# A change to a kernel

A Trainium2 kernel in raw Bass. Each change is traced through the code before it is run; then its result is given, and at the end why.

## The inputs

From the reference program:

~~~python
kernel_name = 'mk_audio_tower_d1_tok_audfeat512_r4_6a5901'
~~~

The reference program's inputs, by name, type and shape:

~~~text
x: float32 [64, 750, 32]
L0_tok_W: float32 [128, 512]
L0_tok_b: float32 [128]
L0_attn_w_qkv: float32 [1536, 128]
L0_attn_reattn_w: float32 [8, 8]
L0_attn_ln_g: float32 [8]
L0_attn_ln_b: float32 [8]
L0_attn_w_out: float32 [128, 512]
L0_attn_b_out: float32 [128]
L0_ffn_gate_w: float32 [8, 128]
L0_ffn_w1: float32 [8, 128, 128]
L0_ffn_b1: float32 [8, 128]
L0_ffn_w2: float32 [8, 128, 128]
L0_ffn_b2: float32 [8, 128]
L0_ffn_sw1: float32 [128, 128]
L0_ffn_sb1: float32 [128]
L0_ffn_sw2: float32 [128, 128]
L0_ffn_sb2: float32 [128]
~~~

## The kernel

This version passes the check below. Parts that the changes do not touch are left out, as marked.

~~~python
from contextlib import ExitStack
import numpy as np
import concourse.bass as bass
from concourse import mybir
F32 = mybir.dt.float32
F32R = mybir.dt.float32r
ALU = mybir.AluOpType
ACT = mybir.ActivationFunctionType
AX_X = mybir.AxisListType.X
B, T, C = 64, 750, 32
PATCH, STRIDE = 16, 8
D = 128
N = (T - PATCH) // STRIDE + 1
HEADS, DH = 8, 64
E = 8
SLOTS = 4
# ... lines 17 to 23 stand in the diff
CHUNKS = 6
STARTS = [0, 15, 30, 46, 61, 76]
HALF = CHUNKS // 2
LN_EPS = 1e-5
# ... lines 28 to 34 stand in the diff
WP = TILES * R
PLACE = (0, 3, 1, 2)
V_TILES = {"V0": (0, 0), "V2": (1, 2), "V3": (2, 3)}
V_READ = {0: [("V2", 1)], 1: [("V3", 1)], 2: [("V0", 1)], 3: [("V0", 1), ("V2", 0), ("V3", 0)]}
SPLIT_SLOT = 1
def table_columns():
    widths = [("ident", 128), ("vecT", 12), ("gate", E), ("ln_g", HEADS), ("ln_b", HEADS // 2), ("diag16", IC),
              ("mixw", HEADS), ("b2", 128), ("rev", TILES * E)]
# ... lines 43 to 47 left out
TABLE, TABLE_WIDTH = table_columns()
EARLY = TABLE["diag16"][0]
ROWS_CT = (COPIES - 1) * COPY + E
BEHIND = {"dots": 0, "max": 0, "exa": 0, "exb": 0, "inv": 0, "mix": 1, "sq": 1, "rstd": 1, "scale": 1,
          "av": 2, "ev": 2}
STEPS = [
    ("dots", 0), ("max", 0), ("av", 0), ("ev", 0), ("mix", 0), ("exa", 0), "Z5", "Z3", "Z2", ("sq", 0), ("exb", 0),
    "Z6", ("inv", 0), "XE", ("dots", 1), ("rstd", 0), ("max", 1), ("scale", 0), "Z8", "Z0", "Z1", ("exa", 1), "XO",
    ("mix", 1), ("exb", 1), ("av", 1), ("inv", 1), ("dots", 2), ("sq", 1), ("ev", 1), ("max", 2), "H0", "Z7", "OP",
# ... lines 57 to 73 stand in the diff
WIDE = tuple(f"T{e}" for e in range(E))
UNITS = ("H0", "H1",)
NBANK = 3
BANK = {step: n % NBANK for n, step in enumerate(FILLS)}
LAYOUT = ("prepT", "prepB", "pA0", "pA1", "prepW", "prepX", "prepO", "pM", "pD", "prepE", "prepG")
SPLIT_STEPS = ("prepT", "pA0", "pA1", "prepW", "prepO")
RAW_SPLITS = ("prepT", "prepW", "prepO")
# ... lines 81 to 87 stand in the diff
    return not isinstance(n, int) or 0 <= n < count
def present(step, G):
    if step in WIDE:
        return True
    if step in LAYOUT:
        return isinstance(G, int) and G in (FIRST, 0)
    if isinstance(step, tuple):
        kind, s = step
        return exists(SLOTS * G + s - BEHIND[kind], B)
    return exists(G + LAG[step], NG)
ORDER_0 = [
    ("dots", 0), ("max", 0), ("exa", 0), ("exb", 0), ("inv", 0), "XE", "XO", "shift", "V3", ("dots", 1), ("max", 1),
    ("mix", 1), ("exa", 1), ("sq", 1), ("exb", 1), "TK", ("rstd", 1), ("inv", 1), ("dots", 2), ("max", 2),
    ("exa", 2), ("scale", 1), "V2", "TH", "NH", ("exb", 2), ("mix", 2), ("sq", 2), ("av", 2), ("dots", 3),
    ("inv", 2), ("ev", 2), "TX", ("rstd", 2), ("max", 3), ("scale", 2), "Y6", "Y0", "Y5", ("exa", 3), "Y2",
    ("mix", 3), "XS", "Y7", ("av", 3), ("sq", 3), ("exb", 3), ("ev", 3), "Y4", "Y1", "Y3", ("rstd", 3), "V0",
    ("inv", 3), ("scale", 3), "prepG", "BS",
]
ORDERS_END = [[
    ("dots", 0), ("mix", 0), ("max", 0), "Z5", ("sq", 0), "Z2", "Z4", "Z0", ("exa", 0), ("av", 0), ("exb", 0),
    ("inv", 0), ("ev", 0), ("dots", 1), ("rstd", 0), ("scale", 0), "Z6", "Z1", ("av", 1), ("max", 1), ("mix", 1),
# ... lines 109 to 121 stand in the diff
        return ORDER_0
    if isinstance(G, int) and G >= LAST - len(ORDERS_END):
        return ORDERS_END[G - LAST]
    return STEPS
def first_hidden(G):
    return next((step for step in order(G) if step[0] == "Z"), None)
def first_scored(G):
    steps = SETUP if isinstance(G, int) and G == FIRST else order(G)
    return next((step for step in steps if step in SCORED), None)
def last_expert(G):
    return [step for step in order(G) if step in EXPERTS][-1]
SETUP = [
    "XE", "XO", "prepT", "prepW", "TK", "TH", "prepO", "NH", "pA0", "pA1", "TX", "pM", "Y7", "Y4", "Y3", "Y1",
    "prepB", "Y6", "Y0", "XS", "Y5", "Y2", "pD", "prepX", "prepE", "V0", "BS",
]
def nth(step, steps):
    return [other for other in SETUP if other in steps].index(step) + 1
def layout_banks():
    last_use = {bank: -1 for bank in range(NBANK)}
    chosen = {}
    for n, step in enumerate(SETUP):
        if step in BANK:
            last_use[BANK[step]] = n
        elif step in LAYOUT and not step.startswith("prep"):
# ... lines 146 to 150 left out
def fills_before(step, G, more=0):
    if step in LAYOUT or (isinstance(G, int) and G == FIRST):
# ... lines 153 to 165 left out
def audio_tower(nc, x, tables, tok_raw, qk_raw, wv_raw, wo_raw, w1_raw, w2_raw, weights_dram, out):
    with ExitStack() as ctx:
        def sb(name, shape, dt=F32):
            return ctx.enter_context(nc.sbuf_tensor(name, shape, dt))
        def split(name, shape):
            return sb(name + "_hi", shape, F32R), sb(name + "_lo", shape, F32R)
        def sem(name):
            return ctx.enter_context(nc.semaphore(name))
# ... lines 174 to 178 left out
        def column(name, rows=128):
            first, count = TABLE[name]
            return table[0:rows, first:first + count]
        ident = column("ident")
# ... lines 183 to 198 left out
        woT_split = split("woT_split", [128, 4, 128])
        wvT = split("wvT", [128, 4, 128])
        A = split("A", [128, HEADS, 128])
        M = sb("M", [128, 128])
        w2_sb = sb("w2_sb", [128, E + 1, 128])
        w2_split = split("w2_split", [128, 2 * len(UNITS), 128])
        w1_split = split("w1_split", [128, E + 1, 128])
        gate_both = sb("gate_both", [128, 2 * E], F32R)
        gateT = gate_both[:, 0:E], gate_both[:, E:2 * E]
        b1_diag = sb("b1_diag", [128, E, 128])
# ... lines 209 to 219 stand in the diff
        vare = [sb(f"vare{k}", [R, TILES]) for k in range(2)]
        rstd = [sb(f"rstd{k}", [R, TILES]) for k in range(2)]
        xn = [sb(f"xn{k}", [R, TILES, 128]) for k in range(2)]
        xT = sb("xT", [128, W])
        xT_split = split("xT_split", [128, WP])
        xV = split("xV", [128, TILES, R])
        xsum = sb("xsum", [128, SLOTS])
        bias = sb("bias", [128, SLOTS])
        bias_old = sb("bias_old", [128, SLOTS])
        yT = sb("yT", [128, 2 * SLOTS, HALF, HEADS, IC])
# ... lines 230 to 235 left out
        sq = sb("sq", [N, CHUNKS, HEADS, IC])
# ... lines 237 to 252 left out
        hot2 = sb("hot2", [R, TILES, E])
        top = sb("top", [R, 8, TILES])
        combine = sb("combine", [R, TILES, 128])
        combT = sb("combT", [128, W], F32R)
        flat = sb("flat", [E, W])
        spread = sb("spread", [128, E, W])
        act1 = sb("act1", [128, E + 1, W])
        act1_split = split("act1_split", [128, E + 1, W])
        def blocks(buffer, first, count):
            flat = buffer.rearrange("p e w -> p (e w)")
# ... lines 263 to 269 stand in the diff
        rest_loaded = sem("rest_loaded")
        tok_loaded = sem("tok_loaded")
        v_rows_loaded = sem("v_rows_loaded")
# ... lines 273 to 277 left out
        x_loaded = sem("x_loaded")
        stored = sem("stored")
# ... lines 280 to 306 left out
        mv_ready = [sem(f"mv_ready{k}") for k in range(2)]
        vare_ready = [sem(f"vare_ready{k}") for k in range(2)]
        rstd_ready = [sem(f"rstd_ready{k}") for k in range(2)]
# ... lines 310 to 315 stand in the diff
        units_ready = sem("units_ready")
        shifted = sem("shifted")
        held = sem("held")
# ... lines 319 to 332 left out
        def at_least(eng, s, value):
            if isinstance(value, int) and value <= 0:
                return
            eng.wait_ge(s, value)
        def wait_filled(eng, step, G=0):
            at_least(eng, filled[BANK[step]], fills_before(step, G, 1))
        def wait_emptied(eng, step, G=0):
            if step in LAYOUT or present(step, G):
                at_least(eng, emptied[BANK[step]], fills_before(step, G, 1))
        def wait_free(eng, step, G=0):
            at_least(eng, emptied[BANK[step]], fills_before(step, G))
        def wait_read(eng, G, earlier, step=None):
# ... lines 345 to 349 left out
            for other, back in earlier:
                if present(other, G - back):
                    place = (position(other, back), back, other)
                    last[BANK[other]] = max(last.get(BANK[other], place), place)
            for _, back, other in last.values():
                if other == step:
                    wait_free(eng, step, G)
                else:
                    wait_emptied(eng, other, G - back)
        def chunked(ps):
# ... lines 360 to 367 stand in the diff
            return ap.rearrange("p (k m) -> p k m", k=4)
        def weight_parts(step):
            (hi, lo), pick_heads, scale = {
                "prepT": (tokT, slice(0, 4), 1.0), "prepW": (wvT, slice(0, 4), 1.0),
                "prepO": (woT_split, slice(0, 4), 1.0),
                "pA0": (A, slice(0, HEADS, 2), DH ** -0.5), "pA1": (A, slice(1, HEADS, 2), DH ** -0.5)}[step]
            raw = {"prepT": tok_sb, "prepW": wv_g, "prepO": wo_sb}
            value = raw[step] if step in raw else by4(bank(step)[:, :])
            return hi[:, pick_heads, :], lo[:, pick_heads, :], scale, value
        def low_units(eng, step, G):
# ... lines 378 to 380 left out
            eng.wait_ge(units_high, len(UNITS) * (G + LAG[step]) + before + 1)
            hi, lo = [m[:, two, :] for m in act1_split]
            eng.tensor_tensor(lo, act1[:, two, :], hi.bitcast(F32), ALU.subtract).then_inc(units_ready, 1)
# ... lines 384 to 390 left out
        def run(eng, do, prepare=None):
            def iteration(G):
                for step in order(G):
# ... lines 394 to 396 left out
                    elif present(step, G):
                        do(step, G)
            for step in SETUP:
                if step not in LAYOUT:
                    do(step, FIRST)
                elif prepare:
                    prepare(step)
            for G in range(FIRST + 1, END):
# ... lines 405 to 420 stand in the diff
            sp.dma_start(qkv[:, 0:8, :], qk_raw[:, 0:8, :]).then_inc(qkv_loaded, 16)
            sp.dma_start(wv_sb, wv_raw).then_inc(wv_loaded, 16)
            sp.dma_start(table[:, EARLY:], tables[:, EARLY:]).then_inc(rest_loaded, 16)
            sp.dma_start(wo_sb, wo_raw).then_inc(wo_loaded, 16)
            sp.dma_start(qkv[:, 8:12, :], qk_raw[:, 8:12, :]).then_inc(v_rows_loaded, 16)
            sp.dma_start(w1_sb, w1_raw).then_inc(experts_loaded, 16)
# ... lines 427 to 433 stand in the diff
                    sp.wait_ge(weights_flat, g + 1)
                    sp.dma_start(weights_dram, flat[:, :]).then_inc(weights_stored, 16)
                    sp.wait_ge(weights_stored, 16 * g + 16)
# ... lines 437 to 450 stand in the diff
                wait_free(pe, step, G)
                return bank(step)
            def transposes(step, G, pieces):
                for o, i, d in pieces:
                    last = pe.transpose(o, i, d)
                last.then_inc(filled[BANK[step]], 1)
            def keep_busy(step, G):
                count = KEEP_BUSY.get((G, step), 0) if isinstance(G, int) else 0
                if count:
                    if G == FIRST:
                        pe.wait_ge(still_tile, 1)
                        tile = act1_split[0]
                    else:
                        pe.wait_ge(exp_ready, B)
# ... lines 465 to 468 left out
            def prepare(step):
# ... lines 470 to 482 left out
                if step in ("pA0", "pA1"):
                    half = int(step[2])
                    rows = slice(DH * half, DH * half + DH)
                    for k in range(4):
                        last = pe.matmul(columns[k], qkv[rows, k, :], qkv[rows, 4 + k, :], start=True, stop=True)
                    last.then_inc(filled[BANK[step]], 1)
                elif step == "pD":
# ... lines 490 to 492 left out
                    last.then_inc(filled[BANK["pD"]], 1)
                else:
                    for k in range(4):
                        last = pe.matmul(ps[:, 0:128], qkv[:, 8 + k, :], woTb[:, k, :], start=(k == 0), stop=(k == 3))
                    last.then_inc(filled[BANK["pM"]], 1)
            def attention(kind, b, s):
                if kind == "dots":
# ... lines 500 to 504 left out
                    for c in range(CHUNKS):
                        o = NS * (c % HALF)
                        rows = yT[:, 2 * PLACE[s] + c // HALF, c % HALF, :, :].rearrange("p h i -> p (h i)")
# ... lines 508 to 531 left out
            def do(step, G):
                keep_busy(step, G)
                if isinstance(step, tuple):
                    kind, s = step
# ... lines 536 to 544 left out
                if step in WIDE:
                    to, n = wide(step)
                    if n == 1:
                        pe.wait_ge(exp_ready, B)
                        pe.wait_ge(aT_ready, B)
                        pe.wait_ge(oT_ready, B)
                    products(to[:, 0:W], [w[:, int(step[1]), :] for w in w1_split], [m[:, 0:W] for m in x2T])\
                        .then_inc(wide_filled, 1)
                    return
                g = G + LAG[step]
                if isinstance(G, int) and G == FIRST:
                    for weight in {"Y0": ["pA0", "pA1"], "BS": ["pM"]}.get(step, []):
# ... lines 557 to 566 stand in the diff
                    if isinstance(G, int):
                        pe.wait_ge(split_ready, len(RAW_SPLITS))
                    pe.wait_ge(oT_ready, SLOTS * g + SLOTS)
                if FILL_BUSY.get(step, 0) and 0 <= g and G < LAST - 2:
                    wait_free(pe, step, G)
                    columns = w1_split[0][:, 0:4, :].rearrange("p e w -> p (e w)")
                    for _ in range(FILL_BUSY[step]):
                        pe.matmul(bank(step)[:, 0:W], columns[:, 0:128], columns[:, 0:W], start=True, stop=True)
                if step == "CT":
                    pe.wait_ge(route, N_ROUTE * (g + 1))
# ... lines 577 to 583 stand in the diff
                    "TX2": [("TH2", 0)],
                    first_scored(G): [("TX", 0)],
                    "V0": [("TX", 0)],
# ... lines 587 to 604 stand in the diff
                    src = hT_tiles if step == "TH" else h2T_tiles
                    transposes(step, G, [(ps[:, R * t:R * t + R], src[:, R * t:R * t + R], ident)
                                         for t in range(TILES)])
                elif step in ("TX", "TX2"):
                    src = xn[step == "TX2"]
                    transposes(step, G, [(ps[:, R * t:R * t + R], src[:, t, :], ident) for t in range(TILES)])
                elif step[0] == "Y" and step != "YF":
                    products(ps[:, 0:W], [a[:, int(step[1]), :] for a in A], [m[:, 0:W] for m in xT_split])\
                        .then_inc(done, 1)
                elif step[0] == "V":
# ... lines 615 to 618 left out
                elif step == "BS":
                    pe.matmul(ps[:, 0:SLOTS], M[:, :], xsum[:, :], start=True, stop=True).then_inc(done, 1)
# ... lines 621 to 637 left out
                elif step == "YF":
# ... lines 639 to 649 left out
                    else:
                        halved_experts = EXPERTS[0:2 * len(UNITS)]
                        for other in [other for other in order(G) if other in EXPERTS + (f"Z{E}",)]:
                            e = int(other[1])
                            if other not in halved_experts:
                                wait_emptied(pe, other, G)
                                pe.matmul(ps[:, 0:W], w2_sb[:, e, :], act1[:, e, :], start=False, stop=False)
                        units = [unit for unit in order(G) if unit in UNITS]
                        for ahead, unit in enumerate(units):
                            pe.wait_ge(units_ready, len(UNITS) * g + ahead + 1)
                            for e in (2 * int(unit[1]), 2 * int(unit[1]) + 1):
                                last = products(ps[:, 0:W], [w[:, e, :] for w in w2_split],
# ... lines 662 to 670 stand in the diff
            def empty(step, G, dst, src, **kw):
                wait_filled(act, step, G)
                act.activation(dst, src, kw.pop("func", ACT.Copy), **kw).then_inc(emptied[BANK[step]], 1)
            def softmax_exp(b, s, half):
                if half == 0:
                    act.wait_ge(max_ready, b + 1)
                    at_least(act, probs_ready, b - 1)
                for c in range(HALF * half, HALF * half + HALF):
                    o = NS * (c % HALF)
# ... lines 680 to 688 left out
            def attention_rstd(b):
# ... lines 690 to 694 left out
                act.activation(arstd[:, :, :], lnvar[:, :, :], ACT.Exp, scale=-0.5).then_inc(arstd_ready, 1)
            act.preload_act_table_set("natural_log_exp_and_others")
            act.wait_ge(pool_consts, 1)
            act.wait_ge(table_loaded, 16)
            def prepare(step):
                if step in SPLIT_STEPS:
                    hi, _, scale, value = weight_parts(step)
# ... lines 702 to 709 left out
                    act.activation(hi, value, ACT.Copy, scale=scale).then_inc(weight_high, 1)
            def do(step, G):
                if isinstance(step, tuple):
                    kind, s = step
# ... lines 714 to 716 left out
                    if kind == "ev":
                        act.wait_ge(av_ready, b + 1)
                        act.activation(oT[0][:, :, PLACE[(s - 2) % SLOTS], :], values(), ACT.Copy).then_inc(oT_high, 1)
# ... lines 720 to 727 left out
                if step == "R2":
                    act.wait_ge(route, N_ROUTE * g + 2)
                    act.activation(exl[:, :, :], shift_l[:, :, :], ACT.Exp).then_inc(exl_ready, 1)
                if step[0] == "H":
# ... lines 732 to 734 left out
                    if step == [other for other in order(G) if other in UNITS][0]:
                        at_least(act, units_ready, len(UNITS) * g)
                        if present("YF", G - 1):
# ... lines 738 to 751 stand in the diff
                elif step == "TX":
                    wait_filled(act, step, G)
                    act.activation(xT_split[0][:, 0:W], ps[:, 0:W], ACT.Copy).then_inc(high_ready[0], 1)
                elif step == "TX2":
                    wait_filled(act, step, G)
                    act.activation(x2T[0][:, 0:W], ps[:, 0:W], ACT.Copy).then_inc(high_ready[1], 1)
                elif step == "CT":
                    wait_filled(act, step, G)
                    act.activation(flat[:, :], ps[0:E, 0:W], ACT.Copy).then_inc(weights_flat, 1)
                    act.activation(combT[0:ROWS_CT, :], ps[0:ROWS_CT, 0:W], ACT.Copy).then_inc(high_ready[2], 1)
                elif step in ("Y0", "Y2", "Y4", "Y6"):
                    empty(step, G, yT[:, :, :, int(step[1]), :], chunked(ps))
                elif step in ("V0", "V2", "V3"):
                    tile, slot = V_TILES[step]
                    rows = min(COPY, N - COPY * tile)
                    wait_filled(act, step, G)
                    act.activation(v_sb[:, slot, :], ps[0:N, :], ACT.Copy)
                    act.activation(v_sb[COPY * tile:COPY * tile + rows, SPLIT_SLOT, :], ps[NS:NS + rows, :], ACT.Copy)\
                       .then_inc(emptied[BANK[step]], 1)
                elif step == f"Z{E}":
                    at_least(act, units_ready, len(UNITS) * (min(g, NG - 2) if isinstance(g, int) else g))
# ... lines 773 to 781 stand in the diff
            dve.memset(act1_split[0][:, 0:1, :].bitcast(F32), 0.0).then_inc(still_tile, 1)
            def empty(step, G, dst, src):
                wait_filled(dve, step, G)
                dve.tensor_copy(dst, src).then_inc(emptied[BANK[step]], 1)
            dve.wait_ge(pool_consts, 1)
            dve.wait_ge(table_loaded, 16)
            steps = [0]
            def halves(hi, lo, value):
                dve.tensor_copy(hi, value).then_inc(halved, 1)
# ... lines 791 to 793 left out
            def prepare(step):
# ... lines 795 to 804 left out
                if step in SPLIT_STEPS:
                    hi, lo, scale, value = weight_parts(step)
# ... lines 807 to 809 left out
                    last.then_inc(split_ready if step in RAW_SPLITS else emptied[BANK[step]], 1)
# ... lines 811 to 819 left out
                if step == "pM":
                    wait_filled(dve, "pM")
                    dve.tensor_copy(M[:, :], bank("pM")[:, 0:128]).then_inc(emptied[BANK["pM"]], 1)
                if step == "prepX":
# ... lines 824 to 827 left out
                    dve.wait_ge(prep, 2)
                    dve.tensor_scalar(mixc[:, :], mixw, mixmean[:, 1:2], None, ALU.subtract).then_inc(prep, 1)
                    dve.wait_ge(prep, 3)
                    dve.tensor_tensor(mixk[:, :, :], diag16.unsqueeze(1).broadcast_to([128, HEADS, IC]),
                                      mixc[:, :].unsqueeze(2).broadcast_to([128, HEADS, IC]), ALU.mult)\
                       .then_inc(mixk_ready, 1)
                if step == "prepE":
                    dve.wait_ge(rest_loaded, 16)
                    wait_filled(dve, "pD")
                    low = slice((COPIES - 1) * COPY, (COPIES - 1) * COPY + E)
                    for r in range(COPIES):
                        rows = slice(COPY * r, COPY * r + E)
                        last = dve.tensor_tensor(b2_sb[rows, :], bank("pD")[rows, 0:128], b2_sb[rows, :], ALU.add)
                    last.then_inc(emptied[BANK["pD"]], 1)
                    wait_emptied(dve, "pD")
                    for r in range(COPIES):
                        rows = slice(COPY * r, COPY * r + E)
                        last = dve.tensor_copy(b2_all[rows, :], b2_sb[rows, :])
# ... lines 846 to 862 left out
            def norm_apply(k, step, G):
# ... lines 864 to 869 left out
                last.then_inc(emptied[BANK[step]], 1)
            def routing(step, G):
# ... lines 872 to 879 left out
                if step == "RT":
                    wait_filled(dve, "RT", G)
                    sums = bank("RT")[:, 0:2 * TILES * E].rearrange("p (t r e) -> p t e r", t=TILES, r=2)
                    dve.tensor_reduce(logit[:, :, :], sums, AX_X, ALU.add).then_inc(emptied[BANK["RT"]], 1)
                    wait_emptied(dve, "RT", G)
# ... lines 885 to 899 left out
                else:
# ... lines 901 to 908 left out
                    rows = combine[:, :, 0:COPIES * COPY].rearrange("p t (r e) -> p t r e", r=COPIES)[:, :, :, 0:E]
# ... lines 910 to 923 left out
            def scale_mixed(b, s):
# ... lines 925 to 928 left out
                scale = arstd[:, :, :].rearrange("p (a c) i -> p a c i", a=2)
# ... lines 930 to 939 left out
            def do(step, G):
                if isinstance(step, tuple):
                    kind, s = step
                    b = SLOTS * G + s - BEHIND[kind]
                    if kind == "max":
                        scores_max(b)
                    if kind == "inv":
                        invert_sums(b, s)
                    if kind == "scale":
                        scale_mixed(b, s)
                    if kind == "ev":
                        dve.wait_ge(oT_high, b + 1)
# ... lines 952 to 957 stand in the diff
                    dve.wait_ge(xT_ready, G + LAG[step] + 1)
                    dve.tensor_reduce(xsum[:, :], xT[:, 0:W].rearrange("p (s n) -> p s n", n=N), AX_X, ALU.add)\
                       .then_inc(xsum_ready, 1)
                if step in ("NH", "NH2"):
                    k = int(step == "NH2")
                    norm_apply(k, ("TH", "TH2")[k], G)
                if step in NO_FILL:
                    return
                if step in WIDE:
                    e = int(step[1])
                    ps, n = wide(step)
                    dve.wait_ge(weights_spread[e // 2], 16 * NG)
                    dve.wait_ge(wide_filled, n)
                    dve.scalar_tensor_tensor(out=act1[:, e, :], in0=ps[:, 0:W], scalar=b1_neg[:, e:e + 1],
                                             in1=spread[:, e, :], op0=ALU.max, op1=ALU.mult).then_inc(wide_emptied, 1)
                    return
                g = G + LAG[step]
# ... lines 975 to 985 stand in the diff
                    at_least(dve, held, g)
                    at_least(dve, shifted, G)
                    wait_filled(dve, step, G)
                    for s in range(SLOTS):
                        last = dve.scalar_tensor_tensor(out=h2T[:, s, :], in0=ps[:, N * s:N * s + N],
                                                        scalar=bias_old[:, s:s + 1], in1=hT_old[:, s, :],
                                                        op0=ALU.add, op1=ALU.add)
                    last.then_inc(emptied[BANK[step]], 1)
                elif step in ("TX", "TX2"):
                    hi, lo = xT_split if step == "TX" else x2T
                    dve.wait_ge(high_ready[int(step == "TX2")], g + 1)
                    dve.tensor_tensor(lo[:, 0:W], ps[:, 0:W], hi[:, 0:W].bitcast(F32), ALU.subtract)\
                       .then_inc(emptied[BANK[step]], 1)
                elif step == "BS":
                    at_least(dve, shifted, G + 1)
                    wait_filled(dve, step, G)
                    dve.tensor_scalar(bias[:, :], ps[:, 0:SLOTS], vecT[:, 11:12], None, ALU.add)\
                       .then_inc(emptied[BANK[step]], 1)
                elif step == "CT":
                    dve.wait_ge(high_ready[2], g + 1)
                    low = combT[COPY:COPY + E, :]
                    dve.tensor_tensor(low, ps[COPY:COPY + E, 0:W], low.bitcast(F32), ALU.subtract)\
                       .then_inc(emptied[BANK[step]], 1)
                elif step in EXPERTS:
                    e = int(step[1])
                    experts = [other for other in order(G) if other in EXPERTS + WIDE]
                    if step == experts[0]:
                        at_least(dve, units_ready, len(UNITS) * (min(g, NG - 2) if isinstance(g, int) else g))
                    if step == [other for other in experts if int(other[1]) // 2 == e // 2][0]:
                        dve.wait_ge(weights_spread[e // 2], 16 * g + 16)
                    wait_filled(dve, step, G)
                    dve.scalar_tensor_tensor(out=act1[:, e, :], in0=ps[:, 0:W], scalar=b1_neg[:, e:e + 1],
# ... lines 1018 to 1031 stand in the diff
            for tile in xV:
                pool.memset(tile[:, :, N:NS].bitcast(F32), 0.0)
            pool.memset(minus_half[:, :], -0.5)
# ... lines 1035 to 1041 left out
            def halve(parts, raw, n):
                hi, lo = parts
                pool.tensor_scalar(hi[:, :, :], raw, 1.0, 0.0, ALU.mult, ALU.add).then_inc(experts_high, 1)
# ... lines 1045 to 1053 left out
            def do(step, G):
                if isinstance(step, tuple):
                    kind, s = step
# ... lines 1057 to 1063 left out
                    if kind == "sq":
                        pool.wait_ge(sq_ready, b + 1)
                        pool.tensor_tensor(sum4[:, :, :, :], sq[:, :, 0:4, :], sq[:, :, 4:8, :], ALU.add)\
# ... lines 1067 to 1069 left out
                            .then_inc(tree2, 1)
                        pool.wait_ge(tree2, b + 1)
                        at_least(pool, lnvar_ready, b)
# ... lines 1073 to 1078 stand in the diff
                    at_least(pool, xsum_ready, g)
                    hi, lo = [m[:, :].bitcast(F32) for m in xT_split]
                    pool.tensor_tensor(xT[:, 0:W], hi[:, 0:W], lo[:, 0:W], ALU.add).then_inc(xT_ready, 1)
                    for packed, part in zip(xV, (hi, lo)):
                        whole = part[:, 0:TILES * N].rearrange("p (t n) -> p t n", n=N)
                        thirds = part[:, TILES * N:TILES * N + NS].rearrange("p (t n) -> p t n", n=COPY)
                        pool.tensor_copy(packed[:, :, 0:N], whole)
                        last = pool.tensor_copy(packed[:, :, NS:NS + COPY], thirds)
# ... lines 1087 to 1089 left out
                if step == "hold":
                    g = G + LAG[step]
                    wait_emptied(pool, "OP", G)
                    if present("YF", G):
                        wait_emptied(pool, "YF", G)
                    pool.tensor_tensor(still[:, :], ones[:, :], ones[:, :], ALU.mult)
                    pool.tensor_copy(h2T_held[:, :, :], h2T[:, :, :]).then_inc(held, 1)
# ... lines 1097 to 1105 left out
                if step == "shift":
                    wait_read(pool, G, [("OP", 0), ("TK", 1), ("BS", 1)])
                    pool.tensor_tensor(bias_old[:, :], bias[:, :], ones[:, :], ALU.mult)
                    pool.tensor_copy(hT_old[:, :, :], hT[:, :, :]).then_inc(shifted, 1)
            run(pool, do, prepare)
def layouts(inputs):
    x, tok_W, tok_b, w_qkv, reattn_w, ln_g, ln_b, w_out, b_out, gate_w, w1, b1, w2, b2, sw1, sb1, sw2, sb2 = [
        np.asarray(inputs[name]) for name in _INS]
    def chunks(w):
        return w.reshape(-1, 128, w.shape[1]).transpose(1, 0, 2)
    tables = np.zeros((128, TABLE_WIDTH), np.float32)
    for name, value in [
            ("ident", np.eye(128)),
            ("vecT", np.concatenate([b1, sb1[None], sb2[None], tok_b[None], b_out[None]]).T),
            ("gate", gate_w.T),
            ("ln_g", np.broadcast_to(ln_g, (128, HEADS))),
            ("ln_b", np.repeat(ln_b.reshape(4, 2).T, DH, axis=0)),
            ("diag16", np.tile(np.eye(IC), (HEADS, 1))),
            ("mixw", np.repeat(reattn_w, IC, axis=0)),
            ("rev", np.broadcast_to(np.tile(np.arange(E, 0, -1), TILES), (128, TILES * E)))]:
        first, count = TABLE[name]
        tables[:, first:first + count] = value
# ... lines 1128 to 1135 stand in the diff
_INS = ['x', 'L0_tok_W', 'L0_tok_b', 'L0_attn_w_qkv', 'L0_attn_reattn_w', 'L0_attn_ln_g', 'L0_attn_ln_b',
        'L0_attn_w_out', 'L0_attn_b_out', 'L0_ffn_gate_w', 'L0_ffn_w1', 'L0_ffn_b1', 'L0_ffn_w2', 'L0_ffn_b2',
        'L0_ffn_sw1', 'L0_ffn_sb1', 'L0_ffn_sw2', 'L0_ffn_sb2']
def kernel(**inputs):
    import concourse.bacc as _bacc
    from concourse.bass_utils import run_bass_kernel_spmd as _run
    nc = _bacc.Bacc("TRN2", target_bir_lowering=False, num_devices=1)
# ... lines 1143 to 1149 stand in the diff
~~~

## The check

Each version is built for the chip and then run in the instruction-level simulator with its race detector on. The run must end, and the outputs must be finite and agree with the reference within bounds. A version can fail by a data race, a semaphore race, a deadlock, NaN or inf, wrong values, a read of memory that it has not written, or a refusal by the build. The simulator fills memory that was never written with NaN and refuses most reads of bytes that still belong to an earlier tile.

## Change 1, to the kernel above

~~~diff
--- before.py
+++ after.py
@@ -17,7 +17,6 @@
 NG = B // SLOTS
 W = SLOTS * N
 NS = 96
-PAIRS = STRIDE * C
 NP2 = N + 1
 KT = PATCH * C // D
 IC = 16
@@ -28,7 +27,6 @@
 N_ROUTE = 18
 ROUTED = {"RT": 2, "R2": 12, "R3": N_ROUTE}
 COPY = 32
-SPREAD_ROWS = 80
 COPIES = 3
 TILES = 3
 R = 128
@@ -57,17 +55,17 @@
     ("rstd", 1), ("scale", 1), "shift", "H1", "TK", "TH2", "Z4", ("exa", 2), "TH", ("mix", 2), ("av", 2), "NH2",
     "NH", ("exb", 2), ("dots", 3), "TX2", ("sq", 2), ("max", 3), "V2", ("exa", 3), ("inv", 2), "RT", "R2",
     ("rstd", 2), "V3", "R3", ("scale", 2), "YF", "TX", "CT", ("ev", 2), ("mix", 3), "XS", "Y6", "Y5", "Y3",
-    ("sq", 3), "Y2", "hold", ("exb", 3), "Y1", ("inv", 3), "OT", ("av", 3), ("ev", 3), "Y4", ("rstd", 3), "Y7",
+    ("sq", 3), "Y2", "hold", ("exb", 3), "Y1", ("inv", 3), ("av", 3), ("ev", 3), "Y4", ("rstd", 3), "Y7",
     ("scale", 3), "Y0", "V0", "BS",
 ]
 LAG = {"XE": 1, "XO": 1, "TK": 1, "TH": 1, "NH": 1, "TX": 1, "BS": 1, "V0": 1, "V2": 0, "V3": 0,
-       "OP": -1, "TH2": -1, "NH2": -1, "TX2": -1, "RT": -1, "R2": -1, "R3": -1, "CT": -1, "hold": -1, "YF": -2, "OT": -2,
+       "OP": -1, "TH2": -1, "NH2": -1, "TX2": -1, "RT": -1, "R2": -1, "R3": -1, "CT": -1, "hold": -1, "YF": -2,
        "shift": 0}
 LAG.update({f"Y{h}": 1 for h in range(HEADS)})
 LAG.update({f"Z{e}": -2 for e in range(E + 1)})
 LAG.update({f"H{k}": -2 for k in range(E // 2 + 1)})
 LAG["XS"] = 1
-NO_FILL = ("shift", "hold", "NH", "NH2", "R2", "R3", "XS", "H0", "H1", "H2", "H3", "H4")
+NO_FILL = ("XE", "XO", "shift", "hold", "NH", "NH2", "R2", "R3", "XS", "H0", "H1", "H2", "H3", "H4")
 FILLS = [step for step in STEPS if isinstance(step, str) and step not in NO_FILL]
 SCORED = tuple(f"Y{h}" for h in range(HEADS))
 EXPERTS = tuple(f"Z{e}" for e in range(E))
@@ -81,7 +79,7 @@
 FIRST, STEADY, END = -1, 2, NG - 2
 LAST = NG + 2
 DIRECT = LAST - 2
-KEEP_BUSY = {(FIRST, "XE"): 13, (FIRST, "TK"): 10, (FIRST, "TX"): 13, (LAST - 2, ("mix", 0)): 8, (LAST - 2, "TH2"): 4,
+KEEP_BUSY = {(FIRST, "XE"): 13, (FIRST, "TK"): 8, (FIRST, "TX"): 13, (LAST - 2, ("mix", 0)): 8, (LAST - 2, "TH2"): 4,
              (LAST - 2, "TX2"): 15, (LAST - 2, "RT"): 6}
 FILL_BUSY = {"CT": 2}
 def exists(n, count):
@@ -109,13 +107,13 @@
     ("ev", 1), ("exa", 1), ("sq", 1), ("exb", 1), "Z7", ("inv", 1), "H0", "OP", ("dots", 2), ("max", 2), ("rstd", 1),
     "Z8", ("scale", 1), ("exa", 2), "TH2", "Z3", ("exb", 2), "NH2", ("av", 2), "H1", ("mix", 2), ("dots", 3),
     ("max", 3), ("ev", 2), ("sq", 2), "TX2", ("inv", 2), ("exa", 3), "RT", "V3", ("exb", 3), "R2", ("rstd", 2), "R3",
-    ("scale", 2), "YF", "shift", "CT", ("mix", 3), ("sq", 3), "V2", "OT", ("inv", 3), ("rstd", 3), ("av", 3), "hold",
+    ("scale", 2), "YF", "shift", "CT", ("mix", 3), ("sq", 3), "V2", ("inv", 3), ("rstd", 3), ("av", 3), "hold",
     ("scale", 3), ("ev", 3),
 ], [
     "Z8", ("mix", 0), ("sq", 0), ("av", 0), ("ev", 0), "Z5", "Z1", "Z0", ("rstd", 0), ("scale", 0), "Z4", "Z6",
-    ("av", 1), ("ev", 1), "Z7", "OP", "Z2", "TH2", "Z3", "NH2", "TX2", "RT", "R2", "R3", "YF", "CT", "OT", "hold",
+    ("av", 1), ("ev", 1), "Z7", "OP", "Z2", "TH2", "Z3", "NH2", "TX2", "RT", "R2", "R3", "YF", "CT", "hold",
 ], [
-    "Z8", "Z0", "Z1", "Z2", "T3", "T4", "T5", "T6", "T7", "YF", "OT",
+    "Z8", "Z0", "Z1", "Z2", "T3", "T4", "T5", "T6", "T7", "YF",
 ]]
 def order(G):
     if isinstance(G, int) and G == 0:
@@ -209,11 +207,11 @@
         b1_neg = sb("b1_neg", [128, E])
         still = sb("still", [128, SLOTS])
         b2_all = sb("b2_all", [128, 128], F32R)
-        xin = sb("xin", [NP2, SLOTS, PAIRS])
-        xe = split("xe", [128, SLOTS, NP2])
-        xo = split("xo", [128, SLOTS, NP2])
-        hT_tiles, h2T_tiles, fT_tiles = [sb(name, [128, WP]) for name in ("hT", "h2T", "fT")]
-        hT, h2T, fT = [m[:, 0:W].rearrange("p (s n) -> p s n", n=N) for m in (hT_tiles, h2T_tiles, fT_tiles)]
+        xin = sb("xin", [128, 2, SLOTS, NP2])
+        xs = split("xs", [128, 2, SLOTS, NP2])
+        hT_tiles, h2T_tiles = [sb(name, [128, WP]) for name in ("hT", "h2T")]
+        hT, h2T = [m[:, 0:W].rearrange("p (s n) -> p s n", n=N) for m in (hT_tiles, h2T_tiles)]
+        fT = sb("fT", [128, W])
         hT_old = sb("hT_old", [128, SLOTS, N])
         stats = [sb(f"stats{k}", [R, TILES, 6]) for k in range(2)]
         mv = [sb(f"mv{k}", [R, TILES, 2]) for k in range(2)]
@@ -263,7 +261,6 @@
             return flat[:, 128 * first:128 * (first + count)].rearrange("p (k m) -> p k m", m=128)
         w1_sb = blocks(act1[:, :, :], 0, E + 1)
         tok_sb, wv_sb, wo_sb, wv_g, woTb = [blocks(spread[:, :, :], 4 * k, 4) for k in range(5)]
-        ostage = sb("ostage", [R, TILES, 128])
         filled = [sem(f"filled{k}") for k in range(NBANK)]
         emptied = [sem(f"emptied{k}") for k in range(NBANK)]
         table_loaded = sem("table_loaded")
@@ -310,6 +307,7 @@
         xsum_ready = sem("xsum_ready")
         high_ready = [sem(f"high_ready{k}") for k in range(3)]
         patch_high = sem("patch_high")
+        patch_low = sem("patch_low")
         xT_ready = sem("xT_ready")
         xV_ready = sem("xV_ready")
         units_high = sem("units_high")
@@ -360,8 +358,11 @@
             whole = ps[:, 0:W]
             return bass.AP(tensor=whole.tensor, offset=whole.offset,
                            ap=[list(whole.ap[0]), [STARTS[HALF], 2 * SLOTS], [STARTS[1], HALF], [1, IC]])
-        def patches(ps):
-            return ps[:, 0:SLOTS * NS].rearrange("p (s n) -> p s n", n=NS)[:, :, 0:NP2]
+        def low_patches(eng, step, G):
+            half = int(step == "XO")
+            eng.wait_ge(patch_high, G + LAG[step] + 1)
+            hi, lo = [m[:, half, :, :] for m in xs]
+            eng.tensor_tensor(lo, xin[:, half, :, :], hi.bitcast(F32), ALU.subtract).then_inc(patch_low, 1)
         def values():
             return ps_av[:, 0:NS * HEADS // 2].rearrange("p (k n) -> p k n", n=NS)[:, :, 0:N]
         def by4(ap):
@@ -405,16 +406,11 @@
                 iteration(G)
             for step, G in TAIL:
                 do(step, G)
-        x_rows = x.rearrange("b t c -> b (t c)")
-        x_pairs = x_rows[:, 0:NP2 * PAIRS].rearrange("b (p k) -> p b k", p=NP2)
-        out_rows = out.rearrange("b p d -> (b p) d").rearrange("(g t) d -> t g d", t=W)
-        out_tiles = out_rows[0:2 * R, :, :].rearrange("(k p) g d -> p k g d", p=R)
         block = ctx.enter_context(nc.Block())
         @block.sync
         def _(sp):
             def load(g):
-                for rows in (slice(0, SPREAD_ROWS), slice(SPREAD_ROWS, NP2)):
-                    sp.dma_start(xin[rows, :, :], x_pairs[rows, bass.ds(SLOTS * g, SLOTS), :]).then_inc(x_loaded, 16)
+                sp.dma_start(xin[:, :, :, :], x[g, :, :, :, :]).then_inc(x_loaded, 16)
             sp.dma_start(table[:, 0:EARLY], tables[:, 0:EARLY]).then_inc(table_loaded, 16)
             load(0)
             sp.dma_start(tok_sb, tok_raw).then_inc(tok_loaded, 16)
@@ -427,7 +423,7 @@
             sp.dma_start(w2_sb[:, :, :], w2_raw).then_inc(experts_loaded, 16)
             def do(step, G):
                 if step == "XO" and exists(G + 2, NG):
-                    wait_filled(sp, "XO", G)
+                    sp.wait_ge(patch_low, 2 * (G + 2))
                     load(G + 2)
                 if step == "CT":
                     g = G + LAG[step]
@@ -437,14 +433,11 @@
                     for k in range(E // 2):
                         two = bass.AP(tensor=weights_dram.tensor, offset=2 * W * k, ap=[[0, 128], [W, 2], [1, W]])
                         sp.dma_start(spread[:, 2 * k:2 * k + 2, :], two).then_inc(weights_spread[k], 16)
-                if step == "OT":
-                    wait_emptied(sp, "OT", G)
-                    sp.dma_start(out_tiles[:, :, bass.ds(G - 2, 1), :], ostage[:, 0:2, :].unsqueeze(2))\
-                      .then_inc(stored, 16)
-                    sp.dma_start(out_rows[2 * R:W, bass.ds(G - 2, 1), :], ostage[0:W - 2 * R, 2:3, :])\
-                      .then_inc(stored, 16)
+                if step == "YF":
+                    wait_emptied(sp, "YF", G)
+                    sp.dma_start(out[:, G + LAG[step], :], fT[:, :]).then_inc(stored, 16)
             run(sp, do)
-            sp.wait_ge(stored, 32 * NG)
+            sp.wait_ge(stored, 16 * NG)
         @block.tensor
         def _(pe):
             def fill(step, G=0):
@@ -557,10 +550,10 @@
                         wait_emptied(pe, weight)
                     if step in ("TK", "V0"):
                         pe.wait_ge(split_ready, nth({"TK": "prepT", "V0": "prepW"}[step], RAW_SPLITS))
-                if step == "XE":
-                    if isinstance(G, int) and G == FIRST:
-                        pe.wait_ge(table_loaded, 16)
-                    pe.wait_ge(x_loaded, 32 * g + 32)
+                if step == "TK":
+                    pe.wait_ge(patch_low, 2 * g + 2)
+                if step == "TH" and isinstance(G, int) and G == FIRST:
+                    pe.wait_ge(table_loaded, 16)
                 if step == "BS":
                     pe.wait_ge(xsum_ready, g + 1)
                 if step == "OP":
@@ -577,7 +570,6 @@
                 if step == "RT" and isinstance(G, int):
                     pe.wait_ge(experts_ready, 3)
                 operands = {
-                    "TK": [("XE", 0), ("XO", 0)],
                     "TH": [("TK", 0)],
                     "TH2": [("OP", 0)],
                     "TX": [("TH", 0)],
@@ -587,18 +579,13 @@
                     "RT": [("TX2", 0)],
                     first_hidden(G): [("TX2", 1)],
                     "YF": [("CT", 1)],
-                    "OT": [("YF", 0)],
                 }
                 wait_read(pe, G, operands.get(step, []), step)
                 ps = bank(step)
                 done = filled[BANK[step]]
-                if step in ("XE", "XO"):
-                    odd = 128 * (step == "XO")
-                    transposes(step, G, [(ps[:, NS * s:NS * s + NP2], xin[:, s, odd:odd + 128],
-                                          ident[0:NP2, 0:NP2]) for s in range(SLOTS)])
-                elif step == "TK":
+                if step == "TK":
                     for k in range(KT):
-                        rows = [m[:, :, k // 2:k // 2 + N] for m in (xe, xo)[k % 2]]
+                        rows = [m[:, k % 2, :, k // 2:k // 2 + N] for m in xs]
                         last = products(ps[:, 0:W], [w[:, k, :] for w in tokT], rows, k == 0, k == KT - 1)
                     last.then_inc(done, 1)
                 elif step in ("TH", "TH2"):
@@ -662,9 +649,6 @@
                                                 [m[:, e, :] for m in act1_split], False,
                                                 unit == units[-1] and e % 2 == 1)
                     last.then_inc(done, 1)
-                elif step == "OT":
-                    transposes(step, G, [(ps[:, R * t:R * t + R], fT_tiles[:, R * t:R * t + R], ident)
-                                         for t in range(TILES)])
             run(pe, do, prepare)
         @block.scalar
         def _(act):
@@ -738,14 +722,15 @@
                             wait_filled(act, "YF", G - 1)
                     two = slice(2 * k, min(2 * k + 2, E + 1))
                     act.activation(act1_split[0][:, two, :], act1[:, two, :], ACT.Copy).then_inc(units_high, 1)
+                if step == "XE":
+                    if present("TK", G - 1) and G != FIRST:
+                        wait_filled(act, "TK", G - 1)
+                    act.wait_ge(x_loaded, 16 * g + 16)
+                    act.activation(xs[0][:, :, :, :], xin[:, :, :, :], ACT.Copy).then_inc(patch_high, 1)
                 if step in NO_FILL:
                     return
                 ps = bank(step)
-                if step in ("XE", "XO"):
-                    wait_filled(act, step, G)
-                    act.activation((xe if step == "XE" else xo)[0][:, :, :], patches(ps), ACT.Copy)\
-                       .then_inc(patch_high, 1)
-                elif step == "TK":
+                if step == "TK":
                     at_least(act, shifted, G + 1)
                     empty(step, G, hT[:, :, :].rearrange("p s n -> p (s n)"), ps[:, 0:W], func=ACT.Identity,
                           bias=vecT[:, 10:11])
@@ -773,9 +758,6 @@
                     wait_filled(act, step, G)
                     act.activation(act1[:, E, :], ps[:, 0:W], ACT.Relu, bias=vecT[:, E:E + 1])\
                        .then_inc(emptied[BANK[step]], 1)
-                elif step == "OT":
-                    at_least(act, stored, 32 * g)
-                    empty(step, G, ostage[:, :, :].rearrange("p t d -> p (t d)"), ps[:, 0:WP])
             run(act, do, prepare)
         @block.vector
         def _(dve):
@@ -952,6 +934,8 @@
                         hi, lo = [m[:, :, PLACE[(s - 2) % SLOTS], :] for m in oT]
                         dve.tensor_tensor(lo, values(), hi.bitcast(F32), ALU.subtract).then_inc(oT_ready, 1)
                     return
+                if step in ("XE", "XO") and isinstance(G, int) and G == FIRST:
+                    low_patches(dve, step, G)
                 if step in ("RT", "R2", "R3"):
                     routing(step, G)
                 if step == "XS":
@@ -975,11 +959,6 @@
                 ps = bank(step)
                 if step in ("Y1", "Y3", "Y5", "Y7"):
                     empty(step, G, yT[:, :, :, int(step[1]), :], chunked(ps))
-                elif step in ("XE", "XO"):
-                    dve.wait_ge(patch_high, 2 * g + 1 + (step == "XO"))
-                    hi, lo = [m[:, :, :] for m in (xe if step == "XE" else xo)]
-                    dve.tensor_tensor(lo, patches(ps), hi.bitcast(F32), ALU.subtract)\
-                       .then_inc(emptied[BANK[step]], 1)
                 elif step in ("TH", "TH2"):
                     norm_stats(int(step == "TH2"), step, G)
                 elif step == "OP":
@@ -1018,14 +997,15 @@
                                              in1=spread[:, e, :], op0=ALU.max, op1=ALU.mult).then_inc(emptied[BANK[step]], 1)
                 elif step == "YF":
                     dve.wait_ge(held, g + 1)
+                    at_least(dve, stored, 16 * g)
                     wait_filled(dve, step, G)
-                    dve.scalar_tensor_tensor(out=fT[:, :, :].rearrange("p s n -> p (s n)"), in0=ps[:, 0:W],
+                    dve.scalar_tensor_tensor(out=fT[:, :], in0=ps[:, 0:W],
                                              scalar=vecT[:, 9:10], in1=h2T_held[:, :, :].rearrange("p s n -> p (s n)"),
                                              op0=ALU.add, op1=ALU.add).then_inc(emptied[BANK[step]], 1)
             run(dve, do, prepare)
         @block.gpsimd
         def _(pool):
-            for tile in (hT_tiles, h2T_tiles, fT_tiles):
+            for tile in (hT_tiles, h2T_tiles):
                 pool.memset(tile[:, W:WP], 0.0)
             for tile in x2T + xT_split:
                 pool.memset(tile[:, W:WP].bitcast(F32), 0.0)
@@ -1073,6 +1053,8 @@
                         pool.tensor_tensor(sumsq[:, :, :], sum2[:, :, 0, :], sum2[:, :, 1, :], ALU.add)\
                             .then_inc(sumsq_ready, 1)
                     return
+                if step in ("XE", "XO") and G != FIRST:
+                    low_patches(pool, step, G)
                 if step == "XS":
                     g = G + LAG[step]
                     wait_emptied(pool, "TX", G)
@@ -1128,8 +1110,9 @@
     first, count = TABLE["b2"]
     for r in range(COPIES):
         tables[COPY * r:COPY * r + E, first:first + count] = b2
+    blocks = x[:, 0:NP2 * STRIDE, :].reshape(NG, SLOTS, NP2, 2, 128)
     experts = [np.concatenate([w, sw[None]]).transpose(1, 0, 2) for w, sw in ((w1, sw1), (w2, sw2))]
-    arrays = {"in_x": x, "tables": tables, "tok_raw": chunks(tok_W.T), "qk_raw": chunks(w_qkv),
+    arrays = {"in_x": blocks.transpose(0, 4, 3, 1, 2), "tables": tables, "tok_raw": chunks(tok_W.T), "qk_raw": chunks(w_qkv),
               "wv_raw": w_qkv[2 * HEADS * DH:].T.reshape(128, 4, 128), "wo_raw": chunks(w_out.T),
               "w1_raw": experts[0], "w2_raw": experts[1]}
     return {name: np.ascontiguousarray(a, np.float32) for name, a in arrays.items()}
@@ -1143,7 +1126,7 @@
     arrays = layouts(inputs)
     args = [nc.dram_tensor(name, a.shape, F32, kind="ExternalInput").ap() for name, a in arrays.items()]
     args.append(nc.dram_tensor("weights", (E, W), F32).ap())
-    args.append(nc.dram_tensor("out_0", (B, N, D), F32, kind="ExternalOutput").ap())
+    args.append(nc.dram_tensor("out_0", (D, NG, W), F32, kind="ExternalOutput").ap())
     audio_tower(nc, *args)
     r = _run(nc, [arrays], core_ids=[0])
-    return r.results[0]["out_0"]
+    return np.ascontiguousarray(np.asarray(r.results[0]["out_0"]).reshape(D, B, N).transpose(1, 2, 0))
~~~

### Trace

1. The hunks, in order.
- Constants: `PAIRS` and `SPREAD_ROWS` go.
- `STEPS` and `LAG` lose "OT". `NO_FILL` gains "XE" and "XO", so `FILLS` shrinks and every entry of `BANK = n % NBANK` is recomputed.
- `KEEP_BUSY` at (FIRST, "TK") goes from 10 to 8.
- `ORDERS_END` loses "OT" in all three lists; nothing else in them moves.
- Buffers: `xin` becomes [128, 2, SLOTS, NP2], `xs` replaces `xe`/`xo`, `fT` becomes [128, W], `ostage` goes.
- Semaphore `patch_low` is new; helper `low_patches` replaces `patches`.
- SP: one load DMA per group, gated by `patch_low`; one store DMA at "YF".
- PE: no XE/XO transposes, no OT; TK waits on `patch_low`; the first TH waits on `table_loaded`.
- ACT: XE copies `xin` to `xs[0]`; OT evacuation goes.
- DVE: low patches at FIRST; YF waits on `stored`.
- Pool: low patches afterwards; the `fT` pad memset goes.
- Host: `in_x` is pre-transposed, `out_0` is (D, NG, W), and the result is transposed back.

2. Host layout. N = (750-16)//8+1 = 92, NP2 = 93, W = 368, NG = 16. The input takes 93*8 = 744 time rows of 32 values, 256 per block, so `reshape(NG, SLOTS, NP2, 2, 128)` fits. `transpose(0, 4, 3, 1, 2)` gives (16, 128, 2, 4, 93), and `x[g]` matches `xin`. TK takes half `k % 2` at offset `k // 2`. For k = 3 that is the second half of block n+1, features 384..511, and its last index is 1+92 = 93, exactly NP2. On the way out, NG*W = 5888 = B*N, and `reshape(D, B, N).transpose(1, 2, 0)` gives (B, N, D). The layout is right.

3. Is `xin` overwritten too early? SP at FIRST waits `patch_low >= 2`, then issues `load(1)`. A middle trip, G = 5, waits for 14 and loads group 7. Both `low_patches` of a group wait for `patch_high`, which ACT raises after its own read of `xin`. So the ACT, DVE and Pool reads all precede the load. ACT waits `16 * g + 16`, and only one load is in flight at a time, so a full multiple of 16 means landed data, as the Trainium skill says of DMA semaphores. Closed.

4. Can DVE and Pool increments of `patch_low` mix? DVE gives 1 and 2 at FIRST. Pool at G = 0 waits `patch_high >= 2`. ACT raises that after x_loaded reaches 32, and SP issues that load only after `patch_low >= 2`. DVE's two increments therefore precede Pool's first. For `xs`, ACT's XE at G waits for TK at G-1 filled, and PE waited `patch_low` before that TK. Old hi and lo reads are finished. Operands are SBUF on Pool, which is legal. Closed.

5. Is `fT` stored before reuse? DVE waits `stored >= 16 * g`: 0 for g = 0, 240 for g = 15. SP waits `wait_emptied(sp, "YF", G)` and then stores one DMA of +16; the end waits for 256 = 16*16. Closed. SBUF use falls: `ostage` goes, `xin` drops from 4096 to 2976 bytes per partition, and `xs` equals the old `xe` plus `xo`.

6. The new banks, from `FILLS` in `STEPS` order: Z5 0, Z3 1, Z2 2, Z6 0, Z8 1, Z0 2, Z1 0, Z7 1, OP 2, TK 0, TH2 1, Z4 2, TH 0, TX2 1, V2 2, RT 0, V3 1, YF 2, TX 0, CT 1, Y6 2, Y5 0, Y3 1, Y2 2, Y1 0, Y4 1, Y7 2, Y0 0, V0 1, BS 2. There are 30 fills. Formerly XE and XO stood between Z6 and Z8, so TH2 was number 12, bank 0, while Z3 was bank 1. Now both are bank 1.

7. Which fills stay unemptied over other steps? Of the fills in `FILLS`, TH and TH2 do. DVE runs `norm_stats` at TH2, but the release is in `norm_apply(k, ("TH", "TH2")[k], G)`, run at NH2, whose end is `last.then_inc(emptied[BANK[step]], 1)`. Between TH2 and NH2 no DVE-evacuated fill may use TH2's bank. In `STEPS` the fills between are Z4 (2) and TH (0), both different from 1. TH (0) to NH has no fill between, since TX2 comes later. In `ORDER_0`, TH and NH are adjacent. These orders close.

8. The tail orders. LAST = 18, so `order(15)` is `ORDERS_END[-3]`. It holds `"TH2", "Z3", ("exb", 2), "NH2"`. At G = 15, TH2 has g = 14 and Z3 has g = 13, both present. PE fills bank 1 with TH2 and then reaches Z3, also bank 1. `wait_free` makes it wait until every earlier fill of bank 1 is emptied, TH2's included.

9. Can DVE release TH2 while PE waits? DVE's order is TH2 (`norm_stats`), then Z3, then NH2. At Z3 the `elif step in EXPERTS` branch runs `wait_filled(dve, step, G)`, which needs PE's Z3 fill. PE needs TH2 emptied, which is DVE's NH2, behind DVE's Z3. The cycle is PE Z3 → DVE NH2 → DVE Z3 → PE Z3. No other engine gives TH2's release: ACT and Pool show no branch for it. ("exb", 2) is not a fill of these banks and offers no exit.

10. Does something hidden break the cycle? The body of `wait_read` and the definition of `TAIL` are partly left out. `wait_read` is called with `step` and shows `wait_free(eng, step, G)` for it, as reuse of a bank requires. `run` executes `TAIL` on each engine as a list of (step, G). Unless that hidden list reorders steps, the cycle stands. A second instance follows in `order(16)`: `"TH2", "Z3", "NH2"`, with Z3 g = 14 and TH2 g = 15.

11. The remaining tail. OP (2) before Z2 (2) in `order(16)` is harmless, because DVE empties OP in its own step. V2 (2) after YF (2) in `order(15)` waits for DVE's YF, which does not need V2. Z0, Z2 and YF share bank 2 in `order(17)`, and each is emptied in turn.

12. Weighing. The new data path, semaphores and layouts all close. The fault is the renumbering of banks: dropping XE and XO from the fills put TH2 and Z3 on one bank, while the end orders still place Z3 between TH2 and NH2. It follows from program order alone and holds on every schedule. Everything before G = 15 is expected to run, after which PE and DVE should stand waiting on each other: a deadlock.

Verdict before the run: it deadlocks (chance of passing: 5 in 100).

### Result

The version deadlocked.

~~~text
DeadlockException: Deadlock detected!
simulate(): machine quiescent with 20 timeline(s) still parked — deadlock:
  core 0 I-10993: parked on SemWait { wait: SyncWait { sync_type: semaphore, id: 159, ant_name: Some("units_high"), wait_mode: sem_ge_imm, wait_value: Some(28), wait_reg: None }, receive_overhead_ns: 35 }
  core 0 I-217: parked on SemWait { wait: SyncWait { sync_type: semaphore, id: 105, ant_name: Some("emptied2"), wait_mode: sem_ge_imm, wait_value: Some(151), wait_reg: None }, receive_overhead_ns: 0 }
  core 0 I-4971: parked on SemWait { wait: SyncWait { sync_type: semaphore, id: 104, ant_name: Some("emptied1"), wait_mode: sem_ge_imm, wait_value: Some(150), wait_reg: None }, receive_overhead_ns: 29 }
  core 0 I-7063: parked on SemWait { wait: SyncWait { sync_type: semaphore, id: 104, ant_name: Some("emptied1"), wait_mode: sem_ge_imm, wait_value: Some(151), wait_reg: None }, receive_overhead_ns: 8 }
[cut]
~~~

## Trying a fix

Step 9 found it: PE's Z3 at G = 15 waits on `emptied1`, 150 likely being TH2's release; 151 would be Z3's own. `units_high` 28 is H1 of group 13, held up behind it. The message is cut. Both end orders must put Z3 before TH2.

~~~diff
--- before.py
+++ after.py
@@ -106,5 +106,5 @@
     ("inv", 0), ("ev", 0), ("dots", 1), ("rstd", 0), ("scale", 0), "Z6", "Z1", ("av", 1), ("max", 1), ("mix", 1),
     ("ev", 1), ("exa", 1), ("sq", 1), ("exb", 1), "Z7", ("inv", 1), "H0", "OP", ("dots", 2), ("max", 2), ("rstd", 1),
-    "Z8", ("scale", 1), ("exa", 2), "TH2", "Z3", ("exb", 2), "NH2", ("av", 2), "H1", ("mix", 2), ("dots", 3),
+    "Z8", ("scale", 1), ("exa", 2), "Z3", "TH2", ("exb", 2), "NH2", ("av", 2), "H1", ("mix", 2), ("dots", 3),
     ("max", 3), ("ev", 2), ("sq", 2), "TX2", ("inv", 2), ("exa", 3), "RT", "V3", ("exb", 3), "R2", ("rstd", 2), "R3",
     ("scale", 2), "YF", "shift", "CT", ("mix", 3), ("sq", 3), "V2", ("inv", 3), ("rstd", 3), ("av", 3), "hold",
@@ -112,5 +112,5 @@
 ], [
     "Z8", ("mix", 0), ("sq", 0), ("av", 0), ("ev", 0), "Z5", "Z1", "Z0", ("rstd", 0), ("scale", 0), "Z4", "Z6",
-    ("av", 1), ("ev", 1), "Z7", "OP", "Z2", "TH2", "Z3", "NH2", "TX2", "RT", "R2", "R3", "YF", "CT", "hold",
+    ("av", 1), ("ev", 1), "Z7", "OP", "Z2", "Z3", "TH2", "NH2", "TX2", "RT", "R2", "R3", "YF", "CT", "hold",
 ], [
     "Z8", "Z0", "Z1", "Z2", "T3", "T4", "T5", "T6", "T7", "YF",
~~~

DVE now empties Z3 in its own step before it reaches TH2, and no fill stands between TH2 and NH2, so PE's wait on bank 1 can always be met. Z3 remains the last expert in both lists, and Z2 still precedes it for `weights_spread[1]`. Fill counts follow the order. The remaining risk is a fault later at G = 15, or at G = 16 or 17, that the deadlock hid, perhaps in left-out lines; the printed waits show none. Chance of passing: 88 in 100.

The patched version passed the check.

The run confirms that both end orders now complete; neither hunk ran alone, and no chip ran the patched version. It cures the cycle, but TH2's fill now waits for Z3's release, and the overlap of Z3 with TH2's statistics is given up. "Both end orders must put Z3 before TH2" is too strong: `"TH2", "NH2", "Z3"` also removes the printed cycle. Reading 150 as TH2's release rests partly on left-out lines of `layout_banks` and `fills_before`, and the printed part of the message does not show DVE's wait for Z3's fill.

## Why change 1 failed

The deciding rule comes from the code: `wait_free` lets PE refill a bank only once all earlier fills of it are emptied, so a fill of TH2's bank that stands between TH2 and NH2 cannot start before NH2, and DVE must not need it, or any later work of PE, before NH2. Before the change XE and XO counted as fills, which gave TH2 index 12 and bank 0, apart from Z3 in bank 1. On a chip the same semaphore waits cannot be satisfied, which the Trainium skill's page "Debugging Trainium Hangs" lists as a cause of hangs: it would hang too (not run).

The trace in hindsight. The forecast was right. Steps 6 to 9 decided it. One sentence of step 6 is false: XE stood between Z6 and Z8, but XO stood between Z1 and Z7. Both stood before TH2, so its old index 12 and bank 0 still hold. Step 2 calls 93 the last index of the slice for k = 3; 93 is the slice's exclusive end and the last index read is 92, so the slice still fits. Step 9's claim that no other engine releases TH2 and step 10's on `TAIL` and `wait_read` rested partly on left-out lines; the deadlock supports them. Step 10's second instance at G = 16 was not reached in the failing run, and the patch changed it together with the first, so no run shows it alone. The pass of the patched version supports the closed steps on values, layout and the new semaphores, which the failing run could not test to the end.

To carry over. When a change adds, removes or moves entries of a list whose index assigns PSUM banks, recompute every bank. Then check, in each special order as well as the steady one, which fills of the same bank stand between a fill and its late release, and whether the releasing engine must wait for one of them, or for work queued behind it, before it reaches that release.
